# Transformer forward pass with adapter, attention layers and per-sample expert feed-forward

A Trainium2 kernel in raw Bass, and a series of changes to it. Each change is traced through the code, then its result is given.

The kernel carries 8 tiles of 128 tokens through the network in `NU` = 4 groups of `J` = 2 tiles, each group being a chain of the steps listed in `STEPS`; the steps whose names begin with `w_` run once. `plan()` is a list scheduler that runs once, before the kernel is built: it places every step of every group in `ORDER`, gives each tensor-engine step that has a `DRAIN` a PSUM bank or a pair of banks, and records in `PREVIOUS` the readers of whatever bank or slot the step takes over. Each engine's program walks `ORDER`, emits its own steps and waits on the `done` semaphores of the steps that feed them. `reuse` adds a wait for each reader in `PREVIOUS`, and loads are waited for through `loaded`, `landed` and `wl_landed`. Some buffers hold one-time data first, such as `fm[2]` and `fm[3]`, which are the two slots of `hg`; `ONCE_BANKS` and `ONCE_SLOTS` give the plan their last readers.

## The inputs

The reference program's inputs, by name, type and shape:

~~~text
x: float32 [32, 32, 128]
itok_B_0_15: int32 [32]
itok_B_34_63: int32 [32]
fside_Bx16xSxS_0: float32 [32, 16, 32, 32]
itok_B_0_7: int32 [32]
condB_gatescore: float32 [32]
mask_Bx1xSxS_bk0: bool [32, 1, 32, 32]
L0_cond_down_W: float32 [32, 128]
L0_cond_down_b: float32 [32]
L0_cond_up_W: float32 [128, 32]
L0_cond_up_b: float32 [128]
L0_cond_expert_W: float32 [16, 32, 32]
L0_cond_expert_b: float32 [16, 32]
L0_cond_domain_emb: float32 [16, 32]
L0_cond_ln_gamma: float32 [128]
L0_cond_ln_beta: float32 [128]
L1_cond_W_ada: float32 [128, 256]
L1_cond_b_ada: float32 [256]
L1_cond_Wq: float32 [128, 128]
L1_cond_bq: float32 [128]
L1_cond_Wk: float32 [128, 128]
L1_cond_bk: float32 [128]
L1_cond_Wv: float32 [128, 128]
L1_cond_bv: float32 [128]
L1_cond_Wo: float32 [128, 128]
L1_cond_bo: float32 [128]
L1_cond_W1: float32 [128, 512]
L1_cond_b1: float32 [512]
L1_cond_W2: float32 [512, 128]
L1_cond_b2: float32 [128]
L1_cond_g2: float32 [128]
L1_cond_beta2: float32 [128]
L2_cond_Wi: float32 [8, 128, 512]
L2_cond_bi: float32 [8, 512]
L2_cond_Wo: float32 [8, 512, 128]
L2_cond_bo: float32 [8, 128]
L2_cond_gamma: float32 [8, 128]
L2_cond_beta: float32 [8, 128]
L3_cond_Wq: float32 [128, 128]
L3_cond_bq: float32 [128]
L3_cond_Wk: float32 [128, 128]
L3_cond_bk: float32 [128]
L3_cond_Wv: float32 [128, 128]
L3_cond_bv: float32 [128]
L3_cond_Wo: float32 [128, 128]
L3_cond_bo: float32 [128]
L3_cond_W1: float32 [128, 512]
L3_cond_b1: float32 [512]
L3_cond_W2: float32 [512, 128]
L3_cond_b2: float32 [128]
L3_cond_gamma1: float32 [128]
L3_cond_beta1: float32 [128]
L3_cond_gamma2: float32 [128]
L3_cond_beta2: float32 [128]
~~~

## The kernel

This version passes the check below. Parts that the changes do not touch are left out, as marked.

~~~python
import math
from contextlib import ExitStack
import concourse.bass as bass
from concourse import mybir
F32 = mybir.dt.float32
I32 = mybir.dt.int32
U8 = mybir.dt.uint8
BF16 = mybir.dt.bfloat16
ALU = mybir.AluOpType
ACT = mybir.ActivationFunctionType
AX = mybir.AxisListType
P = 128
B, S, D = 32, 32, 128
NB = P // S
NT = B // NB
J = 2
NU = NT // J
NS = J * NB
TOK = J * P
H, DH = 16, 8
HG = 4
H4 = H // HG
A = 32
E0, E2 = 16, 8
FF = 512
C = FF // P
VW = H4 * DH + H4
SLOTS = 2
W_SLOTS = 6
EPS = 1e-5
EPS2 = 1e-12
NEG = -1e30
TWO_PI = 2 * math.pi
PI_A = 6.28125
PI_B = 0.00193500518798828125
PI_C = TWO_PI - PI_A - PI_B
ROUND = 1.5 * 2.0**23
WARM_UP = 36
COLS = [
    ("ident", P), ("down_wt", A), ("seq_mask", NB), ("head_mask", H4), ("cvec", 32),
    ("w_ada", 2 * D), ("causal", S),
    ("wqkv1", 3 * D), ("wo1", D), ("w11", FF), ("w21", FF),
    ("wqkv3", 3 * D), ("wo3", D), ("w13", FF), ("w23", FF),
]
COL = {}
# ... lines 46 to 49 left out
NCOL = _at
(C_DOWN_B, C_FREQ, C_PHASE, C_IOTA, C_BV1, C_G2, C_BETA2, C_BV3, C_G31, C_B31, C_G32, C_B32) = range(12)
C_B1_1, C_B1_3 = 12, 16
ROWS = ["g0", "be0", "bqkv1", "bk1", "bv1", "bo1", "b21", "bqkv3", "bk3", "bv3", "bo3", "b23"]
ROW = {n: i * D for i, n in enumerate(ROWS)}
BIAS = {n: i * D for i, n in enumerate(["bq1", "bk1", "bo1", "b21", "bq3", "bk3", "bo3", "b23"])}
N_ROW = len(BIAS) * D
BIAS.update({"bi": N_ROW, "bo2": N_ROW + FF, "gb2": N_ROW + FF + D})
N_BIAS = N_ROW + FF + 3 * D
SPLIT = 3 * 32
CH = 64
AT_EOUT = E2 * FF // CH
AT_ROW = AT_EOUT + E2 * 3 * D // CH
STEPS = """
w_oh0  dve  1900 -    ;
w_ang  dve  2100 -    ;
w_oh2  dve  1050 -    ;
w_ohx  dve  2800 -    ; w_oh2
w_hm   pool 200  -    ;
w_pre  pool 600  -    ;
w_neg  pool 900  -    ;
w_seq  pool 1900 -    ;
w_tb   dve  1400 -    ;
w_bc   sp   2500/100 - ; w_tb
w_be   sp   4000/100 - ; w_tb
w_t3   sp   500/3000 - ;
w_silu act  2000 silu ; w_ang
w_sel  pe   2300 -    ; w_oh0
w_selc dve  1450 -    ; w_sel
w_emb  pe   860  -    ; w_silu w_selc
w_embc dve  800  -    ; w_emb
fs     sp   500/1600 -    ;
fmm    pool 1900 -    ; fs w_neg@0
wla    sp   5600/5800 -    ; w_oh2@0
wlb    sp   5600/5800 -    ;
down   pe   500  -    ;
gelu0  act  460  gelu ; down
expert pe   900  -    ; gelu0 w_selc@0
ebias  dve  410  -    ; expert
up     pe   450  -    ; ebias
res0   dve  420  -    ; up
stat_a dve  780  -    ; res0
rstd_a act  530  ln   ; stat_a
norm_a dve  800  -    ; rstd_a
aff_a  pool 1450 -    ; norm_a
ada    pe   900  -    ; w_embc@0 w_seq@0 aff_a
stat_b dve  780  -    ; aff_a
rstd_b act  530  ln   ; stat_b
norm_b dve  800  -    ; rstd_b
aff_b  dve  860  -    ; norm_b ada
tr_b   pe   250  -    ; aff_b
ev_b   act  370  -    ; tr_b
k1     pe   600  -    ; ev_b w_bc@0 w_ohx@0
qv1    pe   1650 -    ; ev_b w_bc@0 w_ohx@0
kex1   dve  1230 -    ; k1 w_hm@0
evqv1  act  600  -    ; qv1
vbd1   pool 1890 -    ; evqv1
sc1    pe   2100 -    ; evqv1 kex1
sb1    dve  1230 -    ; sc1 fmm
mx1    dve  1230 -    ; sb1
sub1   pool 1910 -    ; mx1
exp1   act  1030 ln   ; sub1
pt1    pe   960  -    ; exp1
evpt1  act  1030 -    ; pt1
ctx1   pe   1200 -    ; evpt1 vbd1 w_pre@0
cn1    dve  800  -    ; ctx1
ct1    pe   250  -    ; cn1
evct1  act  480  -    ; ct1
wo1    pe   650  -    ; evct1
res1   dve  420  -    ; wo1
stat_c dve  780  -    ; res1
rstd_c act  530  ln   ; stat_c
norm_c dve  800  -    ; rstd_c
tr_c   pe   250  -    ; norm_c
ev_c   act  570  -    ; tr_c
ff1    pe   1750 -    ; ev_c
act1   act  1900 gas  ; ff1
fo1    pe   2100 -    ; act1
res2   dve  420  -    ; fo1
tr_d   pe   250  -    ; res2
ev_d   act  370  -    ; tr_d
e1     pe   2500 -    ; ev_d wla wlb w_be@0
gelu2  act  1030 gelu ; e1
et     pe   960  -    ; gelu2
evet   dve  1230 -    ; et
e2     pe   2300 -    ; evet
res3   dve  420  -    ; e2
stat_e dve  780  -    ; res3
gb     pe   300  -    ; res3
rstd_e act  530  ln   ; stat_e
norm_e dve  800  -    ; rstd_e
aff_e  dve  860  -    ; norm_e gb
stat_f dve  780  -    ; aff_e
rstd_f act  530  ln   ; stat_f
norm_f dve  800  -    ; rstd_f
tr_f   pe   250  -    ; norm_f
ev_f   act  570  -    ; tr_f
k3     pe   600  -    ; ev_f
qv3    pe   1650 -    ; ev_f
kex3   dve  1230 -    ; k3
evqv3  act  600  -    ; qv3
vbd3   pool 1890 -    ; evqv3
sc3    pe   2100 -    ; evqv3 kex3
sb3    dve  1230 -    ; sc3
mx3    dve  1230 -    ; sb3
sub3   pool 1910 -    ; mx3
exp3   act  1030 ln   ; sub3
pt3    pe   960  -    ; exp3
evpt3  act  1030 -    ; pt3
ctx3   pe   1200 -    ; evpt3 vbd3
cn3    dve  800  -    ; ctx3
ct3    pe   250  -    ; cn3
evct3  act  480  -    ; ct3
wo3    pe   650  -    ; evct3
res4   dve  420  -    ; wo3
stat_g dve  780  -    ; res4
rstd_g act  530  ln   ; stat_g
norm_g dve  800  -    ; rstd_g
tr_g   pe   250  -    ; norm_g
ev_g   act  570  -    ; tr_g
ff3    pe   1750 -    ; ev_g
act3   act  1900 gelu ; ff3
fo3    pe   2100 -    ; act3
dx     pool 720  -    ; res4
qx     pool 1950 -    ; dx
fin    dve  600  -    ; fo3 qx
store  sp   100/300  -    ; fin
"""
STEP = {}
for _line in STEPS.strip().splitlines():
    _head, _deps = _line.split(";")
    _name, _engine, _ns, _table = _head.split()
    _ns = [int(x) for x in _ns.split("/")]
    STEP[_name] = (_engine, _ns[0], _ns[-1] if len(_ns) > 1 else 0, _table, _deps.split())
DRAIN = {"down": "gelu0", "expert": "ebias", "up": "res0", "tr_b": "ev_b", "k1": "kex1", "qv1": "evqv1",
         "sc1": "sb1", "pt1": "evpt1", "ctx1": "cn1", "ct1": "evct1", "wo1": "res1", "tr_c": "ev_c", "ff1": "act1",
         "fo1": "res2", "tr_d": "ev_d", "e1": "gelu2", "et": "evet", "e2": "res3", "gb": "aff_e", "ada": "aff_b", "tr_f": "ev_f",
         "k3": "kex3", "qv3": "evqv3", "sc3": "sb3", "pt3": "evpt3", "ctx3": "cn3", "ct3": "evct3", "wo3": "res4",
         "tr_g": "ev_g", "ff3": "act3", "fo3": "fin"}
PAIRS = {"sc1", "sc3", "pt1", "pt3", "ff1", "ff3", "e1", "et"}
SLOT_USES = {
    "fm": [("fs", ["sb1"])],
    "wexp_a": [("wla", ["e2"])],
    "wexp_b": [("wlb", ["e2"])],
    "kex": [("kex1", ["sc1"]), ("kex3", ["sc3"])],
    "qv": [("evqv1", ["sc1", "vbd1"]), ("evqv3", ["sc3", "vbd3"])],
    "vbd": [("vbd1", ["ctx1"]), ("vbd3", ["ctx3"])],
    "sc": [("sb1", ["pt1"]), ("sb3", ["pt3"])],
    "pt": [("evpt1", ["ctx1"]), ("gelu2", ["et"]), ("evpt3", ["ctx3"])],
    "hg": [("act1", ["fo1"]), ("evet", ["e2"]), ("act3", ["fo3"])],
}
TRANSFERS = {"fs": 1}
RINGS = {"fm": 4, "qv": 2}
BANKS = 8
ONCE = [n for n in STEP if n.startswith("w_")]
BANK_SEL, BANK_ONCE = (5, 6), 7
ONCE_BANKS = {5: "w_selc", 6: "w_selc", 7: "w_embc"}
ONCE_SLOTS = {("sc", 0): ("w_embc", 0), ("kex", 0): ("expert", NU - 1), ("pt", 1): ("ada", NU - 1),
              ("hg", 0): ("sb1", 2), ("hg", 1): ("sb1", 3)}
BEHIND = {"wlb": ("wla", 0), "wla": ("wlb", 1)}
LOADED_NS = {"w_oh0": 2700, "w_ang": 2700, "w_oh2": 2900, "w_hm": 2600, "w_pre": 2600, "w_neg": 9000, "w_seq": 9000, "w_sel": 6300,
             "down": 6000, "res0": 6500, ("down", 2): 10000, "aff_a": 8000, "w_emb": 9000, "w_tb": 8600, "w_t3": 20000,
             "wla": 12000, "k1": 14000}
PRESETS = 4
SIGNAL = {"pe": 370, "dve": 70, "act": 100, "pool": 60, "sp": 0}
DMA_NS = 2000
TABLE_NS = 1300
TABLE_BIAS = 5000
GROUP_NS = 5000
START_NS = 8000
def slot(buf, u):
    if buf in ("wexp_a", "wexp_b"):
        return "wexp", (u * J + (buf == "wexp_b")) % W_SLOTS
    return buf, u % RINGS.get(buf, SLOTS)
def plan():
    succ = {n: [] for n in STEP}
    for n, (_, _, _, _, deps) in STEP.items():
        for d in deps:
            if not d.endswith("@-1"):
                succ[d.removesuffix("@0")].append(n)
    tail = {}
    for n in reversed(list(STEP)):
        _, ns, land, _, _ = STEP[n]
        tail[n] = ns + land + SIGNAL[STEP[n][0]] + max([tail[m] for m in succ[n]], default=0)
    starts = {}
    for buf, uses in SLOT_USES.items():
        for writer, readers in uses:
            starts.setdefault(writer, []).append((buf, readers))
    rank = {(n, t): tail[n] - GROUP_NS * t for n in STEP for t in range(NU)}
    end = {}
    owner = {b: ([reader], 0) for b, reader in ONCE_BANKS.items()}
    owner.update({s: ([reader], t) for s, (reader, t) in ONCE_SLOTS.items()})
    bank_of, previous, started, issued, order = {}, {}, {}, {}, []
    left = {e: [(n, t) for n in STEP for t in range(1 if n in ONCE else NU) if STEP[n][0] == e] for e in
            ("pe", "dve", "act", "pool", "sp")}
    free = {e: 0 for e in left}
    free["sp"] = START_NS
    table = None
    dma_free = 0
    def freed(what):
        if what not in owner:
            return 0
        readers, t = owner[what]
        times = [end.get((r, t)) for r in readers]
        return None if None in times else max(times)
    def open_bank(n, at):
        found = []
        if n in PAIRS:
            for i in range(0, BANKS, 2):
                x, y = freed(i), freed(i + 1)
                if x is not None and y is not None:
                    found.append((max(x, y, at), 0, max(x, y), i))
        else:
            for i in range(BANKS):
                x, y = freed(i), freed(i ^ 1)
                if x is not None:
                    found.append((max(x, at), y is not None and y <= at, x, i))
        return min(found, default=None)
    while any(left.values()):
        choice = None
        for e, steps in left.items():
            able, seen = [], set()
            for n, t in steps:
                if n in seen:
                    continue
                seen.add(n)
                _, ns, land, tab, deps = STEP[n]
                inputs = [end.get((d, t)) for d in deps if "@" not in d]
                inputs += [end.get((d[:-3], t - 1)) for d in deps if d.endswith("@-1") and t > 0]
                inputs += [end.get((d[:-2], 0)) for d in deps if d.endswith("@0")]
                freed_at = [freed(slot(buf, t)) for buf, _ in starts.get(n, [])]
                if n in DRAIN:
                    inputs += [end.get((d, t)) for d in STEP[DRAIN[n]][4]
                               if d != n and "@" not in d and n not in STEP[d][4]]
                if n in BEHIND and t >= BEHIND[n][1]:
                    inputs.append(issued.get((BEHIND[n][0], t - BEHIND[n][1])))
                if None in inputs or None in freed_at:
                    continue
                at = max([free[e], LOADED_NS.get((n, t), LOADED_NS.get(n, 0) if t == 0 else 0)] + inputs + freed_at)
                bank = None
                if n in DRAIN:
                    taken = open_bank(n, at)
                    if taken is None:
                        continue
                    bank = taken[3]
                    at = max(at, taken[2])
                able.append((at, n, t, bank, e == "act" and tab not in ("-", table)))
            if not able:
                continue
            first = min(c[0] for c in able)
            pick = max((c for c in able if c[0] <= first + WINDOW.get(e, 0)),
                       key=lambda c: rank[c[1], c[2]] - TABLE_BIAS * c[4] - (c[0] - first))
            if choice is None or pick[0] < choice[1][0]:
                choice = e, pick
        e, (at, n, t, bank, switch) = choice
        _, ns, land, tab, _ = STEP[n]
        left[e].remove((n, t))
        order.append((n, e, t))
        if e == "act" and tab != "-":
            table = tab
        free[e] = at + ns + TABLE_NS * switch
        issued[n, t] = free[e]
        end[n, t] = free[e] + SIGNAL[e]
        if land:
            if e == "sp":
                dma_free = max(dma_free, free[e])
                dma_free = end[n, t] = dma_free + land
            end[n, t] = max(dma_free if e == "sp" else 0, free[e] + land) + DMA_NS
        started[n, t] = at
        before = []
        for buf, readers in starts.get(n, []):
            before.append(owner.get(slot(buf, t), ([], 0)))
            owner[slot(buf, t)] = (readers, t)
        if bank is not None:
            for i in (bank, bank + 1) if n in PAIRS else (bank,):
                before.append(owner.get(i, ([], 0)))
                owner[i] = ([DRAIN[n]], t)
            bank_of[n, t] = bank
        previous[n, t] = sorted({(r, bt) for readers, bt in before for r in readers})
    return order, bank_of, previous, started, end
WINDOW = {"act": 1500, "dve": 200}
ORDER, BANK_OF, PREVIOUS, PLANNED, ENDS = plan()
def build(nc, a, out):
    ctx = ExitStack()
    with ctx:
        def sb(name, shape, dt=F32):
            return ctx.enter_context(nc.sbuf_tensor(name, shape, dt))
        def sem(name):
            return ctx.enter_context(nc.semaphore(name))
        ps = ctx.enter_context(nc.psum_tensor("ps", [P, BANKS, 512], F32))
        tab = sb("tab", [P, NCOL])
        rows = sb("rows", [P, 2 * D])
        up33 = sb("up33", [A + 1, D])
        idx0 = sb("idx0", [E0 + 1, B], I32)
        idx1 = sb("idx1", [P, B], I32)
        idx2 = sb("idx2", [SPLIT, B], I32)
        gate = sb("gate", [P, NT])
        mask_u8 = sb("mask_u8", [P, NT * S], U8)
        mask_neg = sb("mask_neg", [P, NT, S])
        idle_bf = sb("idle_bf", [P, P], BF16)
        bias = sb("bias", [SPLIT, N_BIAS], BF16)
        raw = sb("raw", [P, 3, CH])
        parts3 = sb("parts3", [P, 3, CH], BF16)
        ohx = sb("ohx", [SPLIT, B, S], BF16)
        hm8 = sb("hm8", [P, H4])
        def col(name, lo=0, n=None):
            at, w = COL[name]
            return tab[:, at + lo:at + lo + (w if n is None else n)]
        def cvec(i, parts=P):
            at = COL["cvec"][0] + i
            return tab[0:parts, at:at + 1]
        def bias_rows(name, n=D):
            return bias[:, BIAS[name]:BIAS[name] + n]
        def chosen(lo, n):
            return ohx[:].rearrange("r b s -> r (b s)")[:, lo:lo + n]
        ident = col("ident")
        f0 = sb("f0", [E0 + 1, 4, B])
# ... lines 367 to 385 left out
        rstd = sb("rstd", [P, NT])
        mx = sb("mx", [P, NU, HG * J * H4])
        rsum = sb("rsum", [P, NU, J * H])
        fm01 = sb("fm", [P, 2, J, HG, P])
        qv = sb("qv", [P, RINGS["qv"], 2, TOK])
        kex = sb("kex", [P, SLOTS, NS, H4, S])
        vbd = sb("vbd", [P, SLOTS, NS * HG, VW])
        sc = sb("sc", [P, SLOTS, HG, J, P])
        pt = sb("pt", [P, SLOTS, HG, J, P])
        hg = sb("hg", [P, SLOTS, C, J, P])
        fm = [fm01[:, 0], fm01[:, 1], hg[:, 0].rearrange("p c j q -> p (c j q)").rearrange("p (j g q) -> p j g q", j=J, g=HG),
              hg[:, 1].rearrange("p c j q -> p (c j q)").rearrange("p (j g q) -> p j g q", j=J, g=HG)]
        wexp = sb("wexp", [P, W_SLOTS, NB, 2 * FF])
        early = sc[:].rearrange("p k g j q -> p (k g j q)")
        experts0 = early[0:E0 + 1, 0:A * A + 2 * A]
        ada_b = early[0:B, A * A + 2 * A:A * A + 2 * A + 2 * D]
# ... lines 402 to 419 left out
        def arrived(eng, name, u):
            if name in ("wla", "wlb"):
                for b in range(NB):
                    eng.wait_ge(wl_landed[b], 16 * (u * J + (name == "wlb") + 1))
                return
            k = u % len(landed[name])
            eng.wait_ge(landed[name][k], 16 * TRANSFERS[name] * (u // len(landed[name]) + 1))
        def one(name, u):
            return ps[:, BANK_OF[name, u], :]
        def two(name, u):
            at = BANK_OF[name, u]
            return ps[:, at:at + 2, :].rearrange("p b n -> p (b n)")
        def reuse(eng, name, u):
            for reader, ru in PREVIOUS[name, u]:
                eng.wait_ge(done[reader], ru + 1)
        block = ctx.enter_context(nc.Block())
        @block.sync
        def _(sp):
# ... lines 438 to 460 left out
            for name, engine, u in ORDER:
# ... lines 462 to 472 left out
                elif name in ("wla", "wlb"):
                    t = u * J + (name == "wlb")
                    if t == 0:
                        sp.wait_ge(done["w_oh2"], 1)
                    for b in range(NB):
                        if t > 0:
# ... lines 479 to 483 left out
                elif name == "w_bc":
                    sp.wait_ge(done["w_tb"], 1)
                    sp.wait_ge(bias_clear, 1)
                    for q in range(3):
# ... lines 488 to 490 left out
                elif name == "w_be":
                    sp.wait_ge(done["w_tb"], 1)
                    sp.wait_ge(bias_clear, 1)
                    for q in range(3):
# ... lines 495 to 502 left out
                elif name == "store":
                    sp.wait_ge(done["fin"], u + 1)
                    sp.dma_start(out[u * J:(u + 1) * J].rearrange("t p d -> p t d"),
                                 nrm[:, u * J:(u + 1) * J, :]).then_inc(stored, 16)
            sp.wait_ge(stored, 16 * NU)
        @block.tensor
        def _(pe):
# ... lines 510 to 513 left out
            def transpose(dst, src):
                return pe.transpose(dst, src, ident)
            for name, engine, u in ORDER:
# ... lines 517 to 527 left out
                if name == "w_sel":
                    pe.wait_ge(loaded["experts0"], 32)
                    pe.wait_ge(done["w_oh0"], 1)
                    for n in range(2):
                        pe.matmul(ps[0:B, BANK_SEL[n], :], oh0[:, 0, :], experts0[:, n * 512:(n + 1) * 512],
# ... lines 533 to 562 left out
                elif name in ("tr_b", "tr_d"):
                    pe.wait_ge(done["aff_b" if name == "tr_b" else "res2"], u + 1)
                    if u == 0:
                        pe.wait_ge(loaded["ident"], 16)
# ... lines 567 to 572 left out
                elif name in ("k1", "k3"):
                    pe.wait_ge(done["ev_b" if layer == "1" else "ev_f"], u + 1)
                    if u == 0:
                        pe.wait_ge(loaded["tab" + layer], 16)
                        pe.wait_ge(loaded["bias_c"], 48)
                        pe.wait_ge(done["w_ohx"], 1)
                    pe.matmul(o[:, 0:TOK], bias_rows("bk" + layer), chosen(u * TOK, TOK), start=True, stop=False)
                    mm = pe.matmul(o[:, 0:TOK], col("wqkv" + layer, D, D), xu, start=False, stop=True)
                elif name in ("qv1", "qv3"):
                    pe.wait_ge(done["ev_b" if layer == "1" else "ev_f"], u + 1)
                    if u == 0:
                        pe.wait_ge(loaded["tab" + layer], 16)
                        pe.wait_ge(loaded["bias_c"], 48)
                        pe.wait_ge(done["w_ohx"], 1)
                    pe.matmul(o[:, 0:TOK], bias_rows("bq" + layer), chosen(u * TOK, TOK), start=True, stop=False)
                    pe.matmul(o[:, 0:TOK], col("wqkv" + layer, 0, D), xu, start=False, stop=True)
# ... lines 589 to 596 left out
                elif name in ("sc1", "sc3"):
                    pe.wait_ge(done["evqv" + layer], u + 1)
                    pe.wait_ge(done["kex" + layer], u + 1)
                    for n, g in enumerate((0, 2, 1, 3)):
                        if n >= 2:
# ... lines 602 to 617 left out
                elif name in ("ctx1", "ctx3"):
                    pe.wait_ge(done["evpt" + layer], u + 1)
                    pe.wait_ge(done["vbd" + layer], u + 1)
                    if u == 0:
                        pe.wait_ge(done["w_pre"], 1)
                    for j in range(J):
                        for g in range(HG):
# ... lines 625 to 640 left out
                elif name in ("ff1", "ff3"):
                    pe.wait_ge(done["ev_c" if layer == "1" else "ev_g"], u + 1)
                    for c in range(C):
                        mm = pe.matmul(o[:, c * TOK:(c + 1) * TOK], col("w1" + layer, c * P, P), xu,
# ... lines 645 to 684 left out
                elif name == "ada":
                    if u == 0:
                        pe.wait_ge(done["w_embc"], 1)
                        pe.wait_ge(done["w_seq"], 1)
                    for j, t in enumerate(tiles):
                        mm = pe.matmul(o[:, j * 2 * D:(j + 1) * 2 * D], of_seq[:, t * P:(t + 1) * P], emb[:],
# ... lines 691 to 697 left out
        def _(act):
            chain = [0]
            def link(ins):
                chain[0] += 1
                ins.then_inc(achain, 1)
                act.wait_ge(achain, chain[0])
            def spread(name, parts, n):
                return bass.AP(a[name].tensor, 0, [[0, parts], [1, n]])
# ... lines 706 to 713 left out
            for name, engine, u in ORDER:
# ... lines 715 to 721 left out
                if name == "w_silu":
                    act.wait_ge(done["w_ang"], 1)
                    link(act.activation(silu_t[:], ang[:, 0, :], ACT.Sin))
                    ins = act.activation(silu_t[:], silu_t[:], ACT.Silu)
                    table[0] = "silu"
                elif name == "gelu0":
                    act.wait_ge(done["down"], u + 1)
                    table[0] = "gelu"
                    ins = act.activation(hid[:, tl, :].rearrange("p j s -> p (j s)"), one("down", u)[0:A, 0:TOK],
# ... lines 731 to 749 left out
                elif name in ("evqv1", "evqv3"):
                    act.wait_ge(done["qv" + layer], u + 1)
                    ins = act.activation(qv[:, u % RINGS["qv"]].rearrange("p w n -> p (w n)"), one("qv" + layer, u),
                                         ACT.Copy)
# ... lines 754 to 760 left out
                elif name in ("evpt1", "evpt3"):
                    act.wait_ge(done["pt" + layer], u + 1)
                    ins = act.activation(pt[:, k].rearrange("p g j q -> p (g j q)"), two("pt" + layer, u), ACT.Copy)
                elif name in ("evct1", "evct3"):
# ... lines 765 to 775 left out
                elif name == "gelu2":
                    act.wait_ge(done["e1"], u + 1)
                    table[0] = "gelu"
                    ins = act.activation(pt[:, k].rearrange("p g j q -> p (g j q)"), two("e1", u), ACT.Gelu)
                ins.then_inc(done[name], 1)
        @block.vector
        def _(dve):
            chain = [0]
            def link(ins):
                chain[0] += 1
                ins.then_inc(dchain, 1)
                dve.wait_ge(dchain, chain[0])
# ... lines 788 to 792 left out
            for name, engine, u in ORDER:
# ... lines 794 to 831 left out
                elif name == "w_ohx":
                    dve.wait_ge(done["w_oh2"], 1)
                    for q in range(3):
                        part = slice(32 * q, 32 * q + 32)
# ... lines 836 to 849 left out
                elif name == "w_selc":
                    dve.wait_ge(done["w_sel"], 1)
                    for n in range(2):
                        dve.transpose(wsel[:, 16 * n:16 * n + 16, :].rearrange("a o b -> a (o b)"),
                                      ps[0:B, BANK_SEL[n], :])
                    ins = dve.tensor_copy(bias0[:], ps[0:A, BANK_ONCE, 0:B])
                elif name == "w_embc":
                    dve.wait_ge(done["w_emb"], 1)
                    dve.wait_ge(loaded["ada_b"], 16)
                    link(dve.tensor_tensor(emb[:], ps[0:B, BANK_ONCE, 0:2 * D], ada_b, ALU.add))
                    ins = dve.tensor_scalar(emb[:, 0:D], emb[:, 0:D], 1.0, None, ALU.add)
                elif name == "ebias":
                    dve.wait_ge(done["expert"], u + 1)
                    if u == 0:
                        dve.wait_ge(done["w_selc"], 1)
# ... lines 865 to 899 left out
                elif name in ("kex1", "kex3"):
                    dve.wait_ge(done["k" + layer], u + 1)
                    if name == "kex1" and u == 0:
                        dve.wait_ge(done["w_hm"], 1)
                    ins = dve.tensor_tensor(
                        kex[:, k],
# ... lines 906 to 908 left out
                elif name == "sb1":
                    dve.wait_ge(done["sc1"], u + 1)
                    dve.wait_ge(done["fmm"], u + 1)
                    ins = dve.tensor_tensor(sc[:, k], two("sc1", u).rearrange("p (g j q) -> p g j q", g=HG, j=J),
                                            fm[u].rearrange("p j g q -> p g j q"), ALU.add)
                elif name == "sb3":
                    dve.wait_ge(done["sc3"], u + 1)
                    if u == 0:
                        dve.wait_ge(loaded["tab_ada"], 16)
                    ins = dve.tensor_tensor(sc[:, k].rearrange("p g j (h s) -> p (g j h) s", h=H4),
                                            two("sc3", u).rearrange("p (n s) -> p n s", s=S),
                                            col("causal")[:, None, :].broadcast_to([P, HG * J * H4, S]), ALU.add)
                elif name in ("mx1", "mx3"):
                    dve.wait_ge(done["sb" + layer], u + 1)
                    ins = dve.tensor_reduce(mx[:, u, :], sc[:, k].rearrange("p g j (h s) -> p (g j h) s", h=H4), AX.X,
                                            ALU.max)
                elif name in ("cn1", "cn3"):
                    dve.wait_ge(done["ctx" + layer], u + 1)
                    p8 = one("ctx" + layer, u)[:, 0:J * HG * VW].rearrange("p (n w) -> p n w", n=J * HG)
# ... lines 928 to 933 left out
                elif name == "evet":
                    dve.wait_ge(done["et"], u + 1)
                    ins = dve.tensor_copy(hg[:, k].rearrange("p c j q -> p (c j q)"), two("et", u))
                elif name == "fin":
                    dve.wait_ge(done["fo3"], u + 1)
                    dve.wait_ge(done["qx"], u + 1)
                    for j, t in enumerate(tiles):
                        ins = dve.scalar_tensor_tensor(nrm[:, t, :], one("fo3", u)[:, j * D:(j + 1) * D],
                                                       gate[:, t:t + 1], resb[:, t, :], ALU.mult, ALU.add)
                ins.then_inc(done[name], 1)
        @block.gpsimd
        def _(pool):
            chain = [0]
            def link(ins):
                chain[0] += 1
                ins.then_inc(pchain, 1)
                pool.wait_ge(pchain, chain[0])
            pool.memset(idle_bf[:], 0.0).then_inc(idle_ready, 1)
            pool.memset(bias[:], 0.0).then_inc(bias_clear, 1)
            for name, engine, u in ORDER:
# ... lines 954 to 959 left out
                reuse(pool, name, u)
                if name == "w_hm":
                    pool.wait_ge(loaded["small"], 16)
                    ins = pool.tensor_scalar(hm8[:], col("head_mask"), 1.0 / math.sqrt(DH), None, ALU.mult)
                elif name == "w_pre":
                    pool.wait_ge(loaded["small"], 16)
                    ins = pool.tensor_copy(
                        vbd[:].rearrange("p k n w -> p (k n) w")[:, :, H4 * DH:VW],
                        col("seq_mask")[:, None, :].broadcast_to([P, SLOTS * NS * HG, H4]))
                elif name == "w_neg":
                    pool.wait_ge(loaded["mask"], 16)
                    ins = pool.tensor_scalar(mask_neg[:].rearrange("p t k -> p (t k)"), mask_u8[:], NEG, None,
                                             ALU.mult)
                elif name == "w_seq":
                    pool.wait_ge(loaded["ident"], 16)
                    ins = pool.tensor_copy(of_seq.rearrange("b (c s) -> b c s", s=S),
                                           tab[0:B, 0:B, None].broadcast_to([B, B, S]))
                elif name == "aff_a":
                    pool.wait_ge(done["norm_a"], u + 1)
                    if u == 0:
                        pool.wait_ge(loaded["rows"], 16)
                    gain = rows[:, None, 0:D].broadcast_to([P, J, D])
                    offset = rows[:, None, D:2 * D].broadcast_to([P, J, D])
                    link(pool.tensor_tensor(nrm[:, tl, :], nrm[:, tl, :], gain, ALU.mult))
                    ins = pool.tensor_tensor(res[:, tl, :], nrm[:, tl, :], offset, ALU.add)
                elif name == "fmm":
                    arrived(pool, "fs", u)
                    if u == 0:
                        pool.wait_ge(done["w_neg"], 1)
                    slot_fm = fm[u].rearrange("p j g (h s) -> p j (g h) s", h=H4)
                    for j, t in enumerate(tiles):
                        ins = pool.tensor_tensor(slot_fm[:, j], slot_fm[:, j],
                                                 mask_neg[:, t, None, :].broadcast_to([P, H, S]), ALU.add)
                elif name in ("vbd1", "vbd3"):
                    pool.wait_ge(done["evqv" + layer], u + 1)
                    n = NS * HG
                    ins = pool.tensor_tensor(
                        vbd[:, k, :, 0:H4 * DH].rearrange("p n (h d) -> p n h d", h=H4),
                        qv[:, u % RINGS["qv"], 1, :].rearrange("p (n d) -> p n d", d=DH)[:, :, None, :].broadcast_to(
                            [P, n, H4, DH]),
                        col("seq_mask")[:, None, :, None].broadcast_to([P, n, H4, DH]), ALU.mult)
                elif name in ("sub1", "sub3"):
                    pool.wait_ge(done["mx" + layer], u + 1)
                    every = sc[:, k].rearrange("p g j (h s) -> p (g j h) s", h=H4)
                    ins = pool.tensor_tensor(every, every, mx[:, u, :, None].broadcast_to([P, HG * J * H4, S]),
                                             ALU.subtract)
                elif name == "qx":
                    pool.wait_ge(done["dx"], u + 1)
                    if u == 0:
                        pool.wait_ge(loaded["gate"], 16)
                    for t in tiles:
                        ins = pool.tensor_scalar(resb[:, t, :], resb[:, t, :], gate[:, t:t + 1], None, ALU.mult)
                    link(ins)
# ... lines 1013 to 1017 left out
def kernel(**inputs):
# ... lines 1019 to 1024 left out
    def cols(a):
        return np.ascontiguousarray(a.reshape(-1, P).T)
    def chunks(w):
        return w.reshape(C, P, -1).transpose(1, 0, 2).reshape(P, -1)
    p = np.arange(P)
    cvec = np.zeros((P, 32), f)
# ... lines 1031 to 1050 left out
    for l in "13":
        w = {n: v[f"L{l}_cond_{n}"] for n in ("Wq", "Wk", "Wv", "Wo", "W1", "W2")}
        parts.update({"wqkv" + l: np.concatenate([w["Wq"], w["Wk"], w["Wv"]], 1), "wo" + l: w["Wo"],
                      "w1" + l: w["W1"], "w2" + l: chunks(w["W2"])})
    tab = np.concatenate([parts[n] for n, _ in COLS], 1)
# ... lines 1056 to 1080 left out
    for name, x in laid.items():
        x = np.ascontiguousarray(x)
        arrays[f"in_{name}"] = x
        aps[name] = nc.dram_tensor(f"in_{name}", x.shape, _mybir.dt.from_np(x.dtype), kind="ExternalInput").ap()
    out = nc.dram_tensor("out_0", (NT, P, D), _mybir.dt.float32, kind="ExternalOutput").ap()
    aps["vdram"] = nc.dram_tensor("vdram", (SLOTS, P, D), _mybir.dt.float32, kind="Internal").ap()
# ... lines 1087 to 1090 left out
~~~

## The check

Each version is built for the chip and then run in the instruction-level simulator with its race detector on. The run must end, and the outputs must be finite and agree with the reference within bounds. A version can fail by a data race (a PSUM bank conflict among them), a semaphore race, a deadlock, NaN or inf, wrong values, a read of memory that it has not written, or a refusal by the build. The simulator fills memory that was never written with NaN and refuses most reads of bytes that still belong to an earlier tile.

## Change 1, to the kernel above

~~~diff
--- before.py
+++ after.py
@@ -214,9 +214,10 @@
 SIGNAL = {"pe": 370, "dve": 70, "act": 100, "pool": 60, "sp": 0}
 DMA_NS = 2000
 TABLE_NS = 1300
-TABLE_BIAS = 5000
-GROUP_NS = 5000
+TABLE_BIAS = 2500
+GROUP_NS = 3000
 START_NS = 8000
+SHIFT = {}
 def slot(buf, u):
     if buf in ("wexp_a", "wexp_b"):
         return "wexp", (u * J + (buf == "wexp_b")) % W_SLOTS
@@ -327,7 +328,7 @@
             bank_of[n, t] = bank
         previous[n, t] = sorted({(r, bt) for readers, bt in before for r in readers})
     return order, bank_of, previous, started, end
-WINDOW = {"act": 1500, "dve": 200}
+WINDOW = {"act": 500, "dve": 200, "pe": 50}
 ORDER, BANK_OF, PREVIOUS, PLANNED, ENDS = plan()
 def build(nc, a, out):
     ctx = ExitStack()
~~~

The change lowers `TABLE_BIAS` and `GROUP_NS`, narrows the `act` entry of `WINDOW`, adds one for `pe`, and defines an empty `SHIFT`. Two things are to be checked: whether every wait in the new `ORDER` is on a step that can finish without the waiting engine, and whether each reuse of a bank or slot follows the last reader of its earlier contents.

`TABLE_BIAS`, `GROUP_NS` and `WINDOW` act in `rank` and in `pick`, which chooses among the entries of `able`. A step enters `able` only past `if None in inputs or None in freed_at`, and `end[n, t]` is set when a step is placed. `sb1` waits on `done["sc1"]` and `done["fmm"]`, its two entries in `STEPS`; `sc1` waits on `evqv1` and `kex1`, which are its own. `seen` admits only the lowest group left of each step, so a count of `u + 1` means groups 0 to `u`. Every such wait points back in `ORDER`; the earliest unfinished step always has its inputs, and no circle can form.

For reuse, take `hg` slot 1, whose first owner is `("sb1", 3)`. `act1` of group 1 records it, and `reuse` waits for `done["sb1"]` at 4 before `fm[3]` is overwritten. The owner then becomes `fo1` of group 1, and the next writer placed there records that. `sc` slot 1 has no entry in `ONCE_SLOTS`, although `ada_b` lies in it; `sb1` of group 1 follows `sb1` of group 0 on the same engine, and that one waits for `done["w_embc"]`. Banks pass through the same `owner` table, so each reuse follows its last reader under any priorities.

Verdict: it passes the check.

Result: the version passed the check.

## Change 2, to the kernel above

~~~diff
--- before.py
+++ after.py
@@ -149,27 +149,27 @@
 kex3   dve  1230 -    ; k3
 evqv3  act  600  -    ; qv3
 vbd3   pool 1890 -    ; evqv3
-sc3    pe   2100 -    ; evqv3 kex3
+sc3    pe   1450 -    ; evqv3 kex3
 sb3    dve  1230 -    ; sc3
 mx3    dve  1230 -    ; sb3
 sub3   pool 1910 -    ; mx3
 exp3   act  1030 ln   ; sub3
-pt3    pe   960  -    ; exp3
+pt3    pe   880  -    ; exp3
 evpt3  act  1030 -    ; pt3
-ctx3   pe   1200 -    ; evpt3 vbd3
+ctx3   pe   700 -    ; evpt3 vbd3
 cn3    dve  800  -    ; ctx3
-ct3    pe   250  -    ; cn3
+ct3    pe   240  -    ; cn3
 evct3  act  480  -    ; ct3
-wo3    pe   650  -    ; evct3
+wo3    pe   560  -    ; evct3
 res4   dve  420  -    ; wo3
 stat_g dve  780  -    ; res4
 rstd_g act  530  ln   ; stat_g
 norm_g dve  800  -    ; rstd_g
-tr_g   pe   250  -    ; norm_g
+tr_g   pe   240  -    ; norm_g
 ev_g   act  570  -    ; tr_g
-ff3    pe   1750 -    ; ev_g
-act3   act  1900 gelu ; ff3
-fo3    pe   2100 -    ; act3
+ff3    pe   1800 -    ; ev_g
+act3   act  1800 gelu ; ff3
+fo3    pe   1990 -    ; act3
 dx     pool 720  -    ; res4
 qx     pool 1950 -    ; dx
 fin    dve  600  -    ; fo3 qx
~~~

The change alters the planned durations of layer 3's tensor-engine steps from `sc3` to `fo3`, and of `act3`. Two things are to be checked: whether the recomputed `PREVIOUS` makes each writer of a PSUM bank or of `sc`, `pt` and `hg` wait for the earlier readers, and whether the recomputed `ORDER` leaves no two engines waiting on each other.

The edited column is the duration, which `plan()` uses in `tail`, `free` and `end`. `sc3`, `pt3` and `ff3` are in `PAIRS`: `open_bank` takes an even bank only when `freed(i)` and `freed(i + 1)` are both numbers, and the owners of both go into `before`. The new owner is the drain, `sb3`, `evpt3` or `act3`. The slots written by `sb3`, `evpt3` and `act3` pass through the same table, with readers `pt3`, `ctx3` and `fo3`. `reuse` waits for each recorded reader with `ru + 1`, so an earlier reader always comes first, whichever bank the new times select.

The dependency lists are unchanged. A step is placed only when each input has an `end`, so the printed waits, such as `sc3` on `evqv3` and `kex3`, look back in `ORDER`. `fin` waits on `fo3` and `qx`, and the `DRAIN` line adds `qx` to the inputs of `fo3`, so the bank of `fo3` is not taken ahead of an unplaced `qx`. With every edge pointing back, no two engines wait on each other.

Verdict: it passes the check.

Result: the version passed the check.

## Change 3, on top of change 1

~~~diff
--- before.py
+++ after.py
@@ -217,7 +217,6 @@
 TABLE_BIAS = 2500
 GROUP_NS = 3000
 START_NS = 8000
-SHIFT = {}
 def slot(buf, u):
     if buf in ("wexp_a", "wexp_b"):
         return "wexp", (u * J + (buf == "wexp_b")) % W_SLOTS
@@ -985,8 +984,6 @@
                     ins = pool.tensor_tensor(res[:, tl, :], nrm[:, tl, :], offset, ALU.add)
                 elif name == "fmm":
                     arrived(pool, "fs", u)
-                    if u == 0:
-                        pool.wait_ge(done["w_neg"], 1)
                     slot_fm = fm[u].rearrange("p j g (h s) -> p j (g h) s", h=H4)
                     for j, t in enumerate(tiles):
                         ins = pool.tensor_tensor(slot_fm[:, j], slot_fm[:, j],
~~~

The change deletes the empty `SHIFT` and removes the wait on `done["w_neg"]` before the first `fmm`. Two things are to be checked: whether the write of `mask_neg` by `w_neg` is ordered as complete before `fmm` reads it on the same engine, and whether `ORDER` places `w_neg` ahead of the first `fmm`.

`w_neg` writes the whole of `mask_neg` with one Pool `tensor_scalar`, and the first `fmm`, also on Pool, reads `mask_neg[:, t, None, :]` for tiles 0 and 1. What `fmm` still waits on is `arrived(pool, "fs", u)`, a load by SP whose step lists no inputs. Its `reuse` list is empty, because `fmm` is neither a writer in `SLOT_USES` nor a key of `DRAIN`. The Trainium skill's GPSIMD reference says that completion gates only what waits on the instruction's semaphore and does not hold back the next Pool instruction. With the wait on `done["w_neg"]` gone, the read of `mask_neg` is unordered against its write.

`STEPS` lists `w_neg@0` for `fmm`, so `ORDER` does put `w_neg` first. No `link` of `aff_a` comes between: `w_seq` and `w_neg` leave the Pool free at 9000 + 1900 + 900 = 11800 and `fs` of group 0 lands at 8000 + 500 + 1600 + 2000 = 12100, whereas `ebias` alone cannot end before 12240, and `norm_a` and `aff_a` follow it. Queue position is all that is left, so `fmm` races with `w_neg` on `mask_neg`.

Verdict: it fails with a data race.

Result: the version failed with a data race.

~~~text
RaceCondition: Single-core race (core 0)
READ(mask_neg) without proper synchronization with prior op WRITE(mask_neg) which is Pool instruction #11, but this READ is only synchronized with Pool instructions through #4.
Prior Instruction I-3139 :  PL TensorScalarPtr wait:S[loaded_mask]>=16 out=[dt.float32@mask_neg_set:[[256, 128], [1, 256]]] in=[dt.uint8@mask_u8_set:[[256, 128], [1, 256]], -1000000000000000000000000000000] op0=AluOpType.mult reverse0=False op1=AluOpType.bypass reverse1=False apply_transpose=False is_tensor_scalar_addr=False is_scalar_tensor_tensor=False is_tensor_tensor_scan=False negate_second_output=False  update:S[done_w_neg]++1
[cut]
~~~
